# A change to a kernel

A Trainium2 kernel in Tile for eight cores. Each change is traced through the code before it is run; then its result is given, and at the end why.

## The inputs

From the reference program:

~~~python
kernel_name = 'mk_seq_preln_d1_jaxref_r8_d16aee'
_drawn_inputs = setup_float32
def setup_float32(seed: int=0):
    np.random.seed(seed)
    _w = jnp.asarray
    def _L0_attn_setup():
        import jax, jax.numpy as jnp
        import numpy as np
        LN_EPS = 1e-05
        def _phi(x):
            return jax.nn.elu(x) + 1.0
        key = jax.random.key(0)
        ks = jax.random.split(key, 5)
        B, N, D = (4, 1024, 128)
        s = 1.0 / np.sqrt(D)
        return {'H': jax.random.normal(ks[0], (B, N, D), dtype=jnp.float32), 'W_qkv': jax.random.normal(ks[1], (3 * D, D), dtype=jnp.float32) * s, 'b_qkv': jax.random.normal(ks[2], (3 * D,), dtype=jnp.float32) * 0.01, 'W_proj': jax.random.normal(ks[3], (D, D), dtype=jnp.float32) * s, 'b_proj': jax.random.normal(ks[4], (D,), dtype=jnp.float32) * 0.01, 'gamma': jnp.ones((D,), dtype=jnp.float32), 'beta': jnp.zeros((D,), dtype=jnp.float32)}
    _L0_attn_in = _L0_attn_setup()
    def _L0_ffn_setup():
        import jax, jax.numpy as jnp
        import numpy as np
        D_MODEL = 128
        HIDDEN = 512
        N_EXPERTS = 8
        TOP_K = 2
        key = jax.random.key(0)
        k_x, k_r, k_w1, k_w2 = jax.random.split(key, 4)
        x = jax.random.normal(k_x, (2, 128, D_MODEL), dtype=jnp.float32)
        Wr = jax.random.normal(k_r, (D_MODEL, N_EXPERTS), dtype=jnp.float32) * 0.02
        W1 = jax.random.normal(k_w1, (N_EXPERTS, D_MODEL, HIDDEN), dtype=jnp.float32) * 0.02
        W2 = jax.random.normal(k_w2, (N_EXPERTS, HIDDEN, D_MODEL), dtype=jnp.float32) * 0.02
        return {'x': x, 'Wr': Wr, 'W1': W1, 'W2': W2}
    _L0_ffn_in = _L0_ffn_setup()
    _d = {'L0_attn_H': _L0_attn_in['H'], 'L0_attn_W_qkv': _L0_attn_in['W_qkv'], 'L0_attn_b_qkv': _L0_attn_in['b_qkv'], 'L0_attn_W_proj': _L0_attn_in['W_proj'], 'L0_attn_b_proj': _L0_attn_in['b_proj'], 'L0_attn_gamma': _L0_attn_in['gamma'], 'L0_attn_beta': _L0_attn_in['beta'], 'L0_ffn_Wr': _L0_ffn_in['Wr'], 'L0_ffn_W1': _L0_ffn_in['W1'], 'L0_ffn_W2': _L0_ffn_in['W2']}
    _x0 = _d['L0_attn_H']
    _d['L0_attn_H'] = jax.random.normal(jax.random.fold_in(jax.random.key(0), 1), (16, 256, 128), dtype=_x0.dtype)
    del _x0
    return _d
def setup_float32(seed=0):
    import zlib
    import numpy as np
    out = dict(_drawn_inputs(seed))
    spreads = {'L0_attn_gamma': (1.0, 0.2), 'L0_attn_beta': (0.0, 0.1)}
    factors = {'L0_ffn_Wr': 4.756, 'L0_ffn_W1': 4.547, 'L0_ffn_W2': 4.492}
    for name, (base, spread) in spreads.items():
        noise = np.random.default_rng([zlib.crc32(name.encode()), seed]).standard_normal(out[name].shape)
        drawn = base * np.exp(spread * noise) if base else spread * noise
        out[name] = jnp.asarray(drawn.astype(out[name].dtype))
    for name, factor in factors.items():
        out[name] = (out[name] * factor).astype(out[name].dtype)
    return out
def setup_inputs():
    return {k: jnp.asarray(v).astype(jnp.bfloat16) for k, v in setup_float32(0).items()}
~~~

## The kernel

This version passes the check below.

~~~python
import numpy as np
import ml_dtypes
import concourse.tile as tile
import concourse.bass as bass
from concourse import mybir
from concourse.libnrt import PhysicalAddress, get_dma_mask_from_physical, logical_to_physical_core_id
BF = mybir.dt.bfloat16
F32 = mybir.dt.float32
F16 = mybir.dt.float16
I32 = mybir.dt.int32
ALU = mybir.AluOpType
ACT = mybir.ActivationFunctionType
AX = mybir.AxisListType
ET = mybir.EngineType
GROUP = [list(range(8))]
NS = 960
BIG = 12582912.0
def input_shard_spec():
    return {"L0_attn_H": (("core_a", "core_b", "hbm"), None, None)}
def _consts():
    p = np.arange(128)
    ident = np.eye(128)
    cen = ident - 1.0 / 128
    ltri = p[:, None] < p[None, :]
    h_row = p // 8
    h_col = (p // 8 % 4) * 4 + p // 32
    m = h_row[:, None] == h_col[None]
    e = np.arange(8)
    ehx = np.tile(np.concatenate([np.tile(e / 2.0, 4), -0.25 * np.ones(8)])[None], (128, 1))
    cb = np.concatenate([ident, cen, m, ltri, ehx], 1).astype(ml_dtypes.bfloat16)
    sel = np.zeros((128, 128))
    sel[p, p // 64 * 64 + p % 2 * 32 + p % 64 // 2] = 1
    sel = sel.astype(ml_dtypes.bfloat16)
    mha = (p // 8 % 4)[:, None] == np.arange(4)[None]
    slot = p[:, None] + 128 * np.arange(8)[None]
    k = np.arange(7)
    row = np.concatenate([
        64 + 64 * e,
        [0], np.full(8, -BIG - 1),
        (k[:, None] + 6 - e[None]).ravel(),
    ])
    cf = np.concatenate([mha, slot, np.tile(row[None], (128, 1))], 1).astype(np.float32)
    return cb, sel, cf
def kernel(tc, ins, outs):
    nc = tc.nc
    H, Wqkv, bqkv = ins["L0_attn_H"], ins["L0_attn_W_qkv"], ins["L0_attn_b_qkv"]
    Wp, bp = ins["L0_attn_W_proj"], ins["L0_attn_b_proj"]
    gamma, beta = ins["L0_attn_gamma"], ins["L0_attn_beta"]
    Wr, W1, W2 = ins["L0_ffn_Wr"], ins["L0_ffn_W1"], ins["L0_ffn_W2"]
    out = outs[0]
    V, S, G, PE = nc.vector, nc.scalar, nc.gpsimd, nc.tensor
    cb_np, sel_np, cf_np = _consts()
    cbd = nc.inline_tensor(cb_np, name="cbd")
    seld = nc.inline_tensor(sel_np, name="seld")
    cfd = nc.inline_tensor(cf_np, name="cfd")
    with (
        tc.sbuf_pool(name="sb", bufs=1) as sb,
        tc.manual_schedule(engines={ET.PE, ET.SP, ET.Activation, ET.DVE, ET.Pool}),
    ):
        def T(shape, dt, name):
            return sb.tile(shape, dt, name=name)
        S.preload_act_table_set("natural_log_exp_and_others")
        h_sb = T([128, 4, 128], BF, "h_sb")
        for b in range(2):
            nc.sync.dma_start(out=h_sb[b * 64:(b + 1) * 64], in_=H[b].rearrange("(t r) d -> r t d", t=4))
        cb = T([128, 552], BF, "cb")
        nc.sync.dma_start(out=cb[:], in_=cbd[:, :])
        wq_sb = T([128, 3, 128], BF, "wq_sb")
        nc.sync.dma_start(out=wq_sb[:], in_=Wqkv[:, :].rearrange("(s p) c -> p s c", p=128))
        wp_sb = T([128, 128], BF, "wp_sb")
        nc.sync.dma_start(out=wp_sb[:], in_=Wp[:, :])
        wr_sb = T([128, 8], BF, "wr_sb")
        nc.sync.dma_start(out=wr_sb[:], in_=Wr[:, :])
        ga_c = T([128, 1], BF, "ga_c")
        nc.sync.dma_start(out=ga_c[:], in_=gamma[:, None])
        cf = T([128, 85], F32, "cf")
        nc.sync.dma_start(out=cf[:], in_=cfd[:, :])
        be_b = T([128, 128], BF, "be_b")
        nc.sync.dma_start(out=be_b[:], in_=beta[None, :].to_broadcast([128, 128]))
        bp_c = T([128, 1], BF, "bp_c")
        nc.sync.dma_start(out=bp_c[:], in_=bp[:, None])
        be_c = T([128, 1], BF, "be_c")
        nc.sync.dma_start(out=be_c[:], in_=beta[:, None])
        ga_b = T([128, 128], BF, "ga_b")
        nc.sync.dma_start(out=ga_b[:], in_=gamma[None, :].to_broadcast([128, 128]))
        wall = T([128, 2, 8, 512], BF, "wall")
        wo = T([128, 7, 2, 512], BF, "wo")
        sel = T([128, 2, 2, 32], BF, "sel")
        for e in range(8):
            nc.sync.dma_start(out=wall[:, 0, e], in_=W1[e])
        nc.sync.dma_start(out=sel[:], in_=seld[:, :].rearrange("p (a b c) -> p a b c", a=2, b=2))
        for e in range(0, 8, 2):
            nc.sync.dma_start(out=wall[:, 1, e:e + 2].rearrange("p e (c d) -> p (e c) d", c=4), in_=W2[e:e + 2].rearrange("e (c p) d -> p (e c) d", p=128))
        bqz = T([128, 384], BF, "bqz")
        V.memset(bqz[:], 0.0)
        zw = T([128, 512], BF, "zw")
        V.memset(zw[:], 0.0)
        V.memset(bqz[0:2, 0:256], 1.0)
        onesq = T([128, 128], BF, "onesq")
        V.memset(onesq[:], 1.0)
        ones16 = T([128, 128], F16, "ones16")
        V.memset(ones16[:], 1.0)
        vx = T([128, 4, 132], BF, "vx")
        V.memset(vx[:, :, 128:132], 1.0)
        lg = T([128, 4, 9], F32, "lg")
        V.memset(lg[:], -3e38)
        rst = T([128, 4, 9], F32, "rst")
        V.memset(rst[:], 0.0)
        V.memset(rst[:, :, 0:1], -3e38)
        eps = T([128, 1], F32, "eps")
        V.memset(eps[:], 1e-5)
        mone = T([128, 1], F32, "mone")
        V.memset(mone[:], -1.0)
        mo = T([128, 9], F32, "mo")
        V.memset(mo[:], 7.0)
        xg = T([128, 1024], BF, "xg")
        xz = T([128, 4, 128], BF, "xz")
        ysl = T([128, 8, 128], BF, "ysl")
        V.memset(ysl[64:128, 7], 0.0)
        every = [T([128, 8, 256], BF, f"every{a}") for a in range(2)]
        G.dma_start(out=bqz[0:1, 256:384].rearrange("o (hb ha v) -> o hb ha v", hb=4, ha=4),
                    in_=bqkv[256:384].rearrange("(ha hb v) -> hb ha v", hb=4, ha=4)[None])
        G.dma_start(out=bqz[0:1, 0:256], in_=bqkv[None, 0:256])
        ioi = T([128, NS], I32, "ioi")
        G.iota(ioi[:], pattern=[[1, NS]], base=0, channel_multiplier=0)
        iof = T([128, NS], F16, "iof")
        G.tensor_copy(iof[:], ioi[:])
        ident, cen, mask, ltri, ehx = cb[:, 0:128], cb[:, 128:256], cb[:, 256:384], cb[:, 384:512], cb[:, 512:552]
        mha, slot = cf[:, 0:4], cf[:, 4:12]
        thr8, soff, k56 = cf[:, 12:20], cf[:, 20:29], cf[:, 29:85].rearrange("p (k e) -> p k e", k=7)
        with tc.psum_pool(name="ps", bufs=1) as ps:
            def warm(n, tag, cols=256):
                wm = ps.tile([128, 512], F32, name=f"wm{nc.next_id()}", tag=tag)
                for _ in range(n):
                    PE.matmul(wm[:, 0:cols], lhsT=zw[:, 0:128], rhs=zw[:, 0:cols], start=True, stop=True)
            warm(13, "b1")
            HT_ps = ps.tile([128, 512], BF, name="HT_ps", tag="b2")
            for t in range(4):
                PE.transpose(HT_ps[:, t * 128:(t + 1) * 128], h_sb[:, t], ident)
            k_ps = [ps.tile([128, 2, 128], F32, name=f"k_ps{i}", tag=f"b{6 + i}") for i in range(2)]
            for i in range(2):
                PE.matmul(k_ps[i][:], lhsT=onesq[:], rhs=bqz[:, 128:256].unsqueeze(1).to_broadcast([128, 2, 128]), start=True, stop=False)
            wT_ps = ps.tile([128, 384], BF, name="wT_ps", tag="b1")
            for s in range(3):
                PE.transpose(wT_ps[:, s * 128:(s + 1) * 128], wq_sb[:, s], ident)
            wpz = T([128, 4, 128], BF, "wpz")
            wpv = wp_sb[:].rearrange("e (it ig i2 v) -> e it i2 ig v", it=2, ig=4, i2=2)
            def expand(eng, k):
                o, i = wpz[:, k].rearrange("p (a b c) -> p a b c", a=4, b=4), wpv[:, k // 2, k % 2].unsqueeze(2).to_broadcast([128, 4, 4, 8])
                eng.tensor_copy(o, i)
            st1 = T([128, 4, 6], F32, "st1")
            mv1 = T([128, 4, 2], F32, "mv1")
            r1 = T([128, 4], F32, "r1")
            xn = T([128, 4, 128], BF, "xn")
            for i in range(2):
                sl = slice(2 * i, 2 * i + 2)
                for t in (2 * i, 2 * i + 1):
                    V.bn_stats(st1[:, t], h_sb[:, t])
                for t in (2 * i, 2 * i + 1):
                    V.bn_aggr(mv1[:, t], st1[:, t])
                S.activation(r1[:, sl], mv1[:, sl, 1], ACT.Ln, bias=eps[:])
                S.activation(r1[:, sl], r1[:, sl], ACT.Exp, scale=-0.5)
            for k in range(4):
                expand(G, k)
            HT = T([128, 512], BF, "HT")
            for t in range(4):
                V.tensor_scalar(xn[:, t], h_sb[:, t], mv1[:, t, 0:1], r1[:, t:t + 1], op0=ALU.subtract, op1=ALU.mult)
            wT = T([128, 384], BF, "wT")
            S.copy(wT[:, 0:256], wT_ps[:, 0:256])
            S.copy(
                wT[:, 256:384].rearrange("p (hb ha v) -> p ha hb v", hb=4, ha=4),
                wT_ps[:, 256:384].rearrange("p (ha hb v) -> p ha hb v", hb=4, ha=4),
            )
            wc_ps = ps.tile([128, 8], F32, name="wc_ps", tag="b4")
            PE.matmul(wc_ps[:], lhsT=cen, rhs=wr_sb[:], start=True, stop=True)
            wrc = T([128, 8], F32, "wrc")
            S.copy(wrc[:], wc_ps[:])
            wz1_ps = ps.tile([128, 4, 128], F32, name="wz1_ps", tag="b0")
            wzb = T([128, 4, 128], BF, "wzb")
            gaf = T([128, 1], F32, "gaf")
            G.tensor_copy(gaf[:], ga_c[:])
            gm9 = T([128, 9], F32, "gm9")
            G.tensor_scalar(gm9[:, 8:9], gaf[:], 1.0 / 128, None, op0=ALU.mult)
            G.tensor_scalar(gm9[:, 0:8], wrc[:], gaf[:], None, op0=ALU.mult)
            gmb = T([128, 9], BF, "gmb")
            G.tensor_copy(gmb[:], gm9[:])
            gml = T([128, 9], BF, "gml")
            G.tensor_tensor(gml[:], gm9[:], gmb[:], op=ALU.subtract)
            wrh = T([128, 8], BF, "wrh")
            G.tensor_copy(wrh[:], wrc[:])
            wrl = T([128, 8], BF, "wrl")
            G.tensor_tensor(wrl[:], wrc[:], wrh[:], op=ALU.subtract)
            q1 = T([128, 4], F32, "q1")
            G.tensor_scalar(q1[:], r1[:], 1.0, None, op0=ALU.add)
            xT_ps = [ps.tile([128, 256], BF, name=f"xT_ps{i}", tag=f"b{5 - i}") for i in range(2)]
            xT = T([128, 512], BF, "xT")
            for t in range(2):
                PE.transpose(xT_ps[0][:, t * 128:(t + 1) * 128], xn[:, t], ident)
            for k in range(4):
                PE.matmul(wz1_ps[:, k], lhsT=wpz[:, k], rhs=cen, start=True, stop=True)
            for t in range(2):
                PE.transpose(xT_ps[1][:, t * 128:(t + 1) * 128], xn[:, 2 + t], ident)
            S.copy(xT[:, 0:256], xT_ps[0][:])
            V.tensor_copy(xT[:, 256:512], xT_ps[1][:])
            S.copy(wzb[:], wz1_ps[:])
            ek = T([128, 4, 128], BF, "ek")
            kk = T([128, 4, 128], BF, "kk")
            for t in range(4):
                PE.matmul(k_ps[t // 2][:, t % 2], lhsT=xT[:, t * 128:(t + 1) * 128], rhs=wT[:, 128:256], start=False, stop=t % 2 == 1)
            xv = xT[:].rearrange("p (t b r i) -> p b i t r", t=4, b=2, r=4)
            q_ps = [ps.tile([128, 256], F32, name=f"q_ps{b}", tag=f"b{1 - b}") for b in range(2)]
            for b in range(2):
                PE.matmul(q_ps[b][:], lhsT=bqz[:, 0:128], rhs=onesq[:].unsqueeze(1).to_broadcast([128, 2, 128]), start=True, stop=False)
                PE.matmul(q_ps[b][:], lhsT=wT[:, 0:128], rhs=xv[:, b], start=False, stop=True)
            R_ps = ps.tile([128, 9], F32, name="R_ps", tag="b4")
            PE.matmul(R_ps[:], lhsT=cen, rhs=gmb[:], start=True, stop=False)
            PE.matmul(R_ps[:], lhsT=cen, rhs=gml[:], start=False, stop=True)
            Rf = T([128, 9], F32, "Rf")
            Rb = T([128, 9], BF, "Rb")
            Rl = T([128, 9], BF, "Rl")
            v_ps = ps.tile([128, 4, 128], F32, name="v_ps", tag="b3")
            PE.matmul(v_ps[:], lhsT=onesq[:], rhs=bqz[:, 256:384].unsqueeze(1).to_broadcast([128, 4, 128]), start=True, stop=False)
            for t in range(4):
                PE.matmul(v_ps[:, t], lhsT=xT[:, t * 128:(t + 1) * 128], rhs=wT[:, 256:384], start=False, stop=t == 3)
            bsum = T([128, 1], F32, "bsum")
            V.tensor_reduce(bsum[:], be_b[:], axis=AX.X, op=ALU.add)
            wz1 = T([128, 4, 4, 128], BF, "wz1")
            wz3 = T([128, 4, 2, 4, 9], BF, "wz3")
            def masked(dst, src, ha):
                V.tensor_scalar(dst[:, ha], src, mha[:, ha:ha + 1], None, op0=ALU.mult)
            masked(wz1, wzb[:], 2)
            eqq = T([128, 512], BF, "eqq")
            qT = T([128, 512], BF, "qT")
            for i in range(2):
                sl = slice(2 * i, 2 * i + 2)
                S.activation(ek[:, sl], k_ps[i][:], ACT.Exp, bias=mone[:])
                V.scalar_tensor_tensor(kk[:, sl], k_ps[i][:], 1.0, ek[:, sl], op0=ALU.max, op1=ALU.min)
            for b in range(2):
                sl = slice(b * 256, b * 256 + 256)
                S.activation(eqq[:, sl], q_ps[b][:], ACT.Exp, bias=mone[:])
            S.copy(vx[:, :, 0:128], v_ps[:])
            S.copy(Rf[:], R_ps[:])
            S.copy(Rb[:], R_ps[:])
            S.copy(HT[:], HT_ps[:])
            g_ps = [ps.tile([128, 132], F32, name=f"g_ps{b}", tag=f"b{5 - b}") for b in range(2)]
            k1_ps = [ps.tile([128, 1], F32, name=f"k1_ps{b}", tag=f"b{6 + b}") for b in range(2)]
            for t in range(4):
                for b in range(2):
                    PE.matmul(k1_ps[b][:], lhsT=kk[b * 64:(b + 1) * 64, t], rhs=vx[b * 64:(b + 1) * 64, t, 128:129], start=t == 0, stop=t == 3)
            mhab = T([128, 4], BF, "mhab")
            G.tensor_copy(mhab[:], mha)
            G.tensor_tensor(wz1[:, 0], wzb[:], mhab[:, 0:1].unsqueeze(2).to_broadcast([128, 4, 128]), op=ALU.mult)
            kden = T([128, 2, 128], BF, "kden")
            kvbd = T([128, 2, 128], BF, "kvbd")
            for b in range(2):
                sl = slice(b * 256, b * 256 + 256)
                V.scalar_tensor_tensor(qT[:, sl], q_ps[b][:], 1.0, eqq[:, sl], op0=ALU.max, op1=ALU.min)
                V.tensor_scalar(kden[:, b], mask, k1_ps[b][:], None, op0=ALU.mult)
            D_ps = ps.tile([128, 2, 2, 2, 4, 16], F32, name="D_ps", tag="b6")
            U_ps = ps.tile([128, 2, 2, 2, 4, 16], F32, name="U_ps", tag="b7")
            qv = qT[:].rearrange("p (b it ig i2 j) -> p b ig it i2 j", b=2, it=2, ig=4, i2=2)
            def heads(dst, w_, b):
                for hb in range(4):
                    for ig in range(4):
                        PE.matmul(dst[ig * 32:ig * 32 + 32, :, :, b, hb, :], lhsT=w_[:, b, hb * 32:hb * 32 + 32], rhs=qv[:, b, ig],
                                  start=True, stop=True)
            heads(D_ps, kden, 0)
            for t in range(4):
                for b in range(2):
                    PE.matmul(g_ps[b][:, 0:128], lhsT=kk[b * 64:(b + 1) * 64, t], rhs=vx[b * 64:(b + 1) * 64, t, 0:128], start=t == 0, stop=t == 3)
            heads(D_ps, kden, 1)
            G.tensor_tensor(Rl[:], Rf[:], Rb[:], op=ALU.subtract)
            mix = ps.tile([128, 76], F32, name="mix", tag="b1")
            wz3_ps, lb_ps = mix[:, 0:36].rearrange("p (k c) -> p k c", k=4), mix[:, 36:76].rearrange("p (k c) -> p k c", k=5)
            for k in range(4):
                PE.matmul(wz3_ps[:, k], lhsT=wpz[:, k], rhs=Rb[:], start=True, stop=False)
                PE.matmul(wz3_ps[:, k], lhsT=wpz[:, k], rhs=Rl[:], start=False, stop=True)
            for t in range(4):
                for n, r in enumerate((wrh, wrl)):
                    PE.matmul(lb_ps[:, t], lhsT=HT[:, t * 128:(t + 1) * 128], rhs=r[:], start=n == 0, stop=n == 1)
            for n, r in enumerate((wrh, wrl)):
                PE.matmul(lb_ps[:, 4], lhsT=be_c[:].to_broadcast([128, 128]), rhs=r[:], start=n == 0, stop=n == 1)
            for b in range(2):
                V.tensor_tensor(kvbd[:, b], g_ps[b][:, 0:128], mask, op=ALU.mult)
            Dh = D_ps[:].rearrange("p it i2 b hb j -> p it (i2 b hb j)")
            Uh = U_ps[:].rearrange("p it i2 b hb j -> p it (i2 b hb j)")
            rinv = T([128, 2, 256], F32, "rinv")
            oT = T([128, 4, 128], BF, "oT")
            for it in range(2):
                S.activation(rinv[:, it], Dh[:, it], ACT.Ln)
            for it in range(2):
                S.activation(rinv[:, it], rinv[:, it], ACT.Exp, scale=-1.0)
            for b in range(2):
                heads(U_ps, kvbd, b)
            P1 = [ps.tile([128, 2, 128], F32, name=f"P1{i}", tag=f"b{4 * i}") for i in range(2)]
            bpl = bp_c[:].to_broadcast([128, 128])
            for i in range(2):
                PE.matmul(P1[i][:], lhsT=bpl, rhs=cen.unsqueeze(1).to_broadcast([128, 2, 128]), start=True, stop=False)
            lgb = T([128, 4, 8], F32, "lgb")
            wz3b = T([128, 2, 36], BF, "wz3b")
            masked(wz1, wzb[:], 3)
            masked(wz1, wzb[:], 1)
            V.tensor_copy(wz3b[:, 0], mix[:, 0:36])
            V.tensor_tensor(lgb[:], lb_ps[:, 0:4], q1[:].unsqueeze(2).to_broadcast([128, 4, 8]), op=ALU.mult)
            V.tensor_tensor(wz3b[:, 1], mix[:, 0:36], wz3b[:, 0], op=ALU.subtract)
            for it in range(2):
                V.scalar_tensor_tensor(oT[:, 2 * it:2 * it + 2].rearrange("p a b -> p (a b)"), rinv[:, it], 1e6, Uh[:, it], op0=ALU.min, op1=ALU.mult)
            V.tensor_tensor(lgb[:], lgb[:], lb_ps[:, 4].unsqueeze(1).to_broadcast([128, 4, 8]), op=ALU.add)
            for ha in range(4):
                S.activation(wz3[:, ha].rearrange("p l k c -> p (l k c)"), wz3b[:].rearrange("p l c -> p (l c)"), ACT.Copy, scale=mha[:, ha:ha + 1])
            base = T([128, 4, 128], F32, "base")
            G.tensor_tensor(base[:], h_sb[:], mv1[:, :, 0:1].to_broadcast([128, 4, 128]), op=ALU.subtract)
            G.tensor_tensor(base[:], base[:], q1[:].unsqueeze(2).to_broadcast([128, 4, 128]), op=ALU.mult)
            bmean = T([128, 1], F32, "bmean")
            G.tensor_scalar(bmean[:], bsum[:], 1.0 / 128, None, op0=ALU.mult)
            bcen = T([128, 128], F32, "bcen")
            G.tensor_scalar(bcen[:], be_b[:], bmean[:], None, op0=ALU.subtract)
            G.tensor_tensor(base[:], base[:], bcen[:].unsqueeze(1).to_broadcast([128, 4, 128]), op=ALU.add)
            mub = T([128, 4], F32, "mub")
            G.tensor_scalar(mub[:], mv1[:, :, 0], bmean[:], None, op0=ALU.add)
            P3 = ps.tile([128, 4, 9], F32, name="P3", tag="b3")
            for n, r in enumerate((Rb[:], Rl[:])):
                PE.matmul(P3[:], lhsT=bpl, rhs=r.unsqueeze(1).to_broadcast([128, 4, 9]), start=n == 0, stop=False)
            for ks, i in (((0, 1), 1), ((0, 1), 0), ((2, 3), 1), ((2, 3), 0)):
                for k in ks:
                    PE.matmul(P1[i][:], lhsT=oT[:, k], rhs=wz1[:, 2 * i:2 * i + 2, k], start=False, stop=k == 3)
            st2 = T([128, 2, 6], F32, "st2")
            mv2 = T([128, 4, 2], F32, "mv2")
            junk = T([128, 4, 129], BF, "junk")
            r2 = T([128, 4], F32, "r2")
            g1 = T([128, 4, 128], F32, "g1")
            for t in range(2):
                V.bn_stats(st2[:, t], P1[1][:, t])
            for t in range(2):
                V.bn_aggr(mv2[:, 2 + t], st2[:, t])
            warm(2, "b5")
            for hl in range(2):
                for k in range(4):
                    PE.matmul(P3[:], lhsT=oT[:, k], rhs=wz3[:, :, hl, k], start=False, stop=hl == 1 and k == 3)
            for t in range(2):
                S.activation(junk[:, t, 0:128], P1[0][:, t], ACT.Square, scale=128 ** -0.5, accum_out=mv2[:, t, 1:2])
            S.activation(r2[:], mv2[:, :, 1], ACT.Ln, bias=eps[:])
            S.activation(r2[:], r2[:], ACT.Exp, scale=-0.5)
            def gammas(i):
                V.tensor_tensor(g1[:, 2 * i:2 * i + 2], P1[i][:], ga_b[:].unsqueeze(1).to_broadcast([128, 2, 128]), op=ALU.mult)
            gammas(1)
            gammas(0)
            lgv = lg[:, :, 1:9]
            V.tensor_tensor(lgv, P3[:, :, 0:8], r2[:].unsqueeze(2).to_broadcast([128, 4, 8]), op=ALU.mult)
            mu = T([128, 4], F32, "mu")
            V.tensor_tensor(mu[:], P3[:, :, 8], r2[:], op=ALU.mult)
            V.tensor_tensor(lgv, lgv, lgb[:], op=ALU.add)
            seen = T([128, 4, 9], F32, "seen")
            V.tensor_tensor_scan(seen[:].rearrange("p a b -> p (a b)"), rst[:].rearrange("p a b -> p (a b)"), lg[:].rearrange("p a b -> p (a b)"), 0.0, op0=ALU.add, op1=ALU.max)
            m1 = seen[:, :, 8]
            eq = T([128, 4, 9], F32, "eq")
            V.tensor_tensor(eq[:], seen[:], m1.unsqueeze(2).to_broadcast([128, 4, 9]), op=ALU.is_equal)
            oh = T([128, 4, 8], BF, "oh")
            V.tensor_tensor(oh[:], eq[:, :, 1:9], eq[:, :, 0:8], op=ALU.subtract)
            t1 = T([128, 2, 128], F32, "t1")
            xs = T([128, 4, 128], F32, "xs")
            xm = T([128, 4, 128], F32, "xm")
            xc = T([128, 4, 128], BF, "xc")
            ss3 = T([128, 4], F32, "ss3")
            r3 = T([128, 4], F32, "r3")
            me = T([128, 4], F32, "me")
            for t in (2, 3):
                S.activation(t1[:, t - 2], g1[:, t], ACT.Copy, scale=r2[:, t:t + 1])
                G.tensor_tensor(xs[:, t], t1[:, t - 2], base[:, t], op=ALU.add)
            for t in (0, 1):
                V.scalar_tensor_tensor(xs[:, t], g1[:, t], r2[:, t:t + 1], base[:, t], op0=ALU.mult, op1=ALU.add)
            G.tensor_tensor(me[:], mu[:], mu[:], op=ALU.mult)
            G.tensor_tensor(xm[:, 2], xs[:, 2], mu[:, 2:3].to_broadcast([128, 128]), op=ALU.subtract)
            for t in (2, 3, 0, 1):
                S.activation(junk[:, t, 0:128], xs[:, t], ACT.Square, scale=128 ** -0.5, accum_out=ss3[:, t:t + 1])
            G.tensor_tensor(ss3[:], ss3[:], me[:], op=ALU.subtract)
            G.tensor_tensor(xm[:, 0:2], xs[:, 0:2], mu[:, 0:2].unsqueeze(2).to_broadcast([128, 2, 128]), op=ALU.subtract)
            S.activation(r3[:], ss3[:], ACT.Ln, bias=eps[:])
            S.activation(r3[:], r3[:], ACT.Exp, scale=-0.5)
            S.activation(xc[:, 2], xm[:, 2], ACT.Copy, scale=r3[:, 2:3])
            G.tensor_tensor(xc[:, 0:2], xm[:, 0:2], r3[:, 0:2].unsqueeze(2).to_broadcast([128, 2, 128]), op=ALU.mult)
            S.preload_act_table_set("gelu_and_others")
        with tc.psum_pool(name="fps", bufs=1, reuse_waits="tile") as fp:
            def warm(n, tag, cols=256):
                wm = fp.tile([128, 512], F32, name=f"wm{nc.next_id()}", tag=tag)
                for _ in range(n):
                    PE.matmul(wm[:, 0:cols], lhsT=zw[:, 0:128], rhs=zw[:, 0:cols], start=True, stop=True)
            warm(8, "rk")
            rk = fp.tile([128, 5, 8], F32, name="rk", tag="rk")
            PE.matmul(rk[:].rearrange("p a b -> p (a b)"), lhsT=onesq[:], rhs=ehx, start=True, stop=False)
            for u in range(4):
                PE.matmul(rk[:, u + 1:5], lhsT=onesq[:], rhs=oh[:, u].unsqueeze(1).to_broadcast([128, 4 - u, 8]), start=False, stop=False)
            PE.matmul(rk[:, 0:4], lhsT=ltri, rhs=oh[:], start=False, stop=True)
            warm(8, "pr")
            V.tensor_scalar(mo[:, 1:9], rk[:, 4], 0.9985 / 64, BIG, op0=ALU.mult, op1=ALU.add)
            ge = T([128, 4, 8], F32, "ge")
            V.tensor_tensor(ge[:], rk[:, 0:4], thr8.unsqueeze(1).to_broadcast([128, 4, 8]), op=ALU.is_ge)
            cum = T([128, 9], F32, "cum")
            V.tensor_tensor_scan(cum[:], soff, mo[:], 0.0, op0=ALU.add, op1=ALU.add)
            V.tensor_tensor(ge[:], ge[:], oh[:], op=ALU.mult)
            ro = T([128, 4, 16], F32, "ro")
            V.tensor_tensor(ro[:, :, 0:8], rk[:, 0:4], oh[:], op=ALU.mult)
            V.scalar_tensor_tensor(ro[:, :, 8:16], cum[:, 0:8].unsqueeze(1).to_broadcast([128, 4, 8]), 64.0, ge[:], op0=ALU.mult, op1=ALU.mult)
            le = T([128, 7, 8], F32, "le")
            V.tensor_tensor(le[:], cum[:, 1:9].unsqueeze(1).to_broadcast([128, 7, 8]), k56, op=ALU.is_le)
            pos = T([128, 4], F32, "pos")
            V.tensor_reduce(pos[:], ro[:], axis=AX.X, op=ALU.add)
            eoff = T([128, 7], F32, "eoff")
            V.tensor_reduce(eoff[:], le[:], axis=AX.X, op=ALU.add)
            eoi = T([128, 7], I32, "eoi")
            V.tensor_scalar(eoi[:], eoff[:], 7.0, None, op0=ALU.min)
            dg = T([128, 4, 128], F16, "dg")
            for t in range(2):
                G.tensor_tensor(dg[:, t], ident, pos[:, t:t + 1].to_broadcast([128, 128]), op=ALU.mult)
            for k in (0, 2, 1, 4, 3, 6, 5):
                if k in (2, 4, 6):
                    reg = nc.sync.value_load(eoi[0:1, k:k + 1], min_val=0, max_val=7)
                    nc.sync.dma_start(out=wo[:, k].unsqueeze(2), in_=wall[:, :, bass.ds(reg, 1)])
                else:
                    reg = G.value_load(eoi[0:1, k:k + 1], min_val=0, max_val=7)
                    G.tensor_copy(wo[:, k].unsqueeze(2), wall[:, :, bass.ds(reg, 1)])
            G.tensor_tensor(xz[:], xs[:], mub[:].unsqueeze(2).to_broadcast([128, 4, 128]), op=ALU.add)
            P_ = [T([128, NS], BF, f"P{t}") for t in range(4)]
            part = (slice(0, 256), slice(256, 512), slice(512, NS))
            xg_ps = [fp.tile([128, p_.stop - p_.start], F32, name=f"xg_ps{i}", tag=("x0", "x1", "y0")[i]) for i, p_ in enumerate(part)]
            def w(layer, tl, c):
                return wall[:, layer, tl, c * 128:c * 128 + 128] if tl < 8 else wo[:, tl - 8, layer, c * 128:c * 128 + 128]
            h_ps, hT = {}, {}
            def layer1(pr):
                n = 2 if pr < 7 else 1
                h_ps[pr] = fp.tile([128, 4, 128], F32, name=f"h_ps{pr}", tag="h", bufs=2)
                hT[pr] = T([128, 4, 128], BF, f"hT{pr}")
                for q in range(n):
                    for c in range(4):
                        PE.matmul(h_ps[pr][:, c, q * 64:q * 64 + 64], lhsT=w(0, 2 * pr + q, c), rhs=xg[:, pr * 128 + q * 64:pr * 128 + q * 64 + 64], start=True, stop=True)
                S.activation(hT[pr][:, :, 0:64 * n], h_ps[pr][:, :, 0:64 * n], ACT.Gelu)
            def layer2(pr0):
                y_ps = fp.tile([128, 2, 128], F32, name=f"y_ps{pr0}", tag=f"x{pr0 // 2 % 2}")
                for i, pr in enumerate((pr0, pr0 + 1)):
                    n = 2 if pr < 7 else 1
                    for c in range(4):
                        for q in range(n):
                            PE.matmul(y_ps[q * 64:q * 64 + 64, i], lhsT=hT[pr][:, c, q * 64:q * 64 + 64], rhs=w(1, 2 * pr + q, c), start=c == 0, stop=c == 3)
                if pr0 < 6:
                    V.tensor_copy(ysl[:, pr0:pr0 + 2], y_ps[:])
                else:
                    V.tensor_copy(ysl[:, 6], y_ps[:, 0])
                    V.tensor_copy(ysl[0:64, 7], y_ps[0:64, 1])
            def scatter(i):
                for t in (2, 3, 0, 1):
                    V.tensor_scalar(P_[t][:, part[i]], iof[:, part[i]], pos[:, t:t + 1], None, op0=ALU.is_equal)
            def gather(i, eng):
                for n, t in enumerate((2, 0, 1, 3)):
                    PE.matmul(xg_ps[i][:], lhsT=xc[:, t], rhs=P_[t][:, part[i]], start=n == 0, stop=n == 3)
                (eng.copy if eng is S else eng.tensor_copy)(xg[:, part[i]], xg_ps[i][:])
            PT = [T([128, 512], BF, f"PT{s}") for s in range(8)]
            def perm(pr):
                V.tensor_scalar(PT[pr][:], prow[:], slot[:, pr:pr + 1], None, op0=ALU.is_equal)
            def unsort(pr, halves=(0, 1)):
                for a in halves:
                    for s in range(2):
                        PE.matmul(out_ps[2 * a + s][:], lhsT=PT[pr][:, a * 256 + s:a * 256 + 256:2], rhs=ysl[:, pr], start=pr == 0, stop=pr == 7)
            scatter(0)
            V.tensor_scalar(xc[:, 3], xs[:, 3], mu[:, 3:4], r3[:, 3:4], op0=ALU.subtract, op1=ALU.mult)
            scatter(1)
            gather(0, V)
            gather(1, S)
            layer1(0)
            layer1(1)
            for t in (2, 3):
                V.tensor_scalar(dg[:, t], ident, pos[:, t:t + 1], None, op0=ALU.mult)
            scatter(2)
            pr_ps = fp.tile([128, 2, 4, 64], F32, name="pr_ps", tag="pr")
            prow = T([128, 512], F16, "prow")
            for t in range(4):
                PE.matmul(pr_ps[:, :, t, :], lhsT=ones16[:], rhs=dg[:, t], start=True, stop=True)
            lg2 = T([128, 4, 8], F32, "lg2")
            V.scalar_tensor_tensor(lg2[:], oh[:], -1e30, lgv, op0=ALU.mult, op1=ALU.add)
            m2 = T([128, 4], F32, "m2")
            V.tensor_reduce(m2[:], lg2[:], axis=AX.X, op=ALU.max)
            z = T([128, 4], F32, "z")
            V.tensor_tensor(z[:], m1, m2[:], op=ALU.subtract)
            V.tensor_tensor(z[:], z[:], r3[:], op=ALU.mult)
            gather(2, V)
            S.copy(prow[:], pr_ps[:].rearrange("p b t r -> p (b t r)"))
            zb = T([128, 4], BF, "zb")
            zp = T([128, 4], F32, "zp")
            X = T([128, 4, 128], F32, "X")
            layer1(2)
            layer1(3)
            perm(0)
            perm(1)
            layer2(0)
            layer1(4)
            layer1(5)
            S.activation(z[:], z[:], ACT.Tanh, scale=0.5)
            perm(2)
            perm(3)
            layer2(2)
            V.tensor_scalar(zb[:], z[:], 0.5, 0.5, op0=ALU.mult, op1=ALU.add)
            out_ps = [fp.tile([128, 128], F32, name=f"out_ps{t}", tag=g) for t, g in enumerate(("rk", "pr", "sp", "y0"))]
            unsort(0, (0,))
            unsort(1, (0,))
            perm(4)
            perm(5)
            layer1(6)
            layer1(7)
            unsort(2, (0,))
            unsort(3, (0,))
            layer2(4)
            perm(6)
            perm(7)
            zp_ps = fp.tile([128, 4], F32, name="zp_ps", tag="h", bufs=2)
            X_ps = fp.tile([128, 4, 128], F32, name="X_ps", tag="h", bufs=2)
            for k in range(4):
                for t in range(4):
                    PE.matmul(X_ps[t * 32:t * 32 + 32, k], lhsT=sel[:, k // 2, k % 2], rhs=xz[:, t], start=True, stop=True)
            for k in range(4):
                for t in range(4):
                    PE.matmul(zp_ps[t * 32:t * 32 + 32, k:k + 1], lhsT=sel[:, k // 2, k % 2], rhs=zb[:, t:t + 1], start=True, stop=True)
            S.copy(X[:], X_ps[:])
            S.copy(zp[:], zp_ps[:])
            layer2(6)
            for pr in (4, 5):
                unsort(pr, (0,))
            for pr in range(3):
                unsort(pr, (1,))
            for pr in (6, 7):
                unsort(pr, (0,))
            for pr in range(3, 8):
                unsort(pr, (1,))
            res = [T([128, 2, 128], BF, f"res{a}") for a in range(2)]
            for k in range(4):
                V.scalar_tensor_tensor(res[k // 2][:, k % 2], out_ps[k][:], zp[:, k:k + 1], X[:, k], op0=ALU.mult, op1=ALU.add)
            pieces = [(0, slice(0, 64)), (0, slice(64, 128)), (1, slice(0, 128))]
            with tc.collective(replica_groups=GROUP, shared_outs=[e[:] for e in every], sems=3) as cc:
                for arm in tc.SwitchCoreId([ET.Pool], n=256):
                    rank = arm.logical % 8
                    me = arm.pa.phys
                    route = []
                    for r in range(8):
                        src = logical_to_physical_core_id(arm.logical - rank + r, arm.node_id_4, trn_type="TRN2")
                        dst = logical_to_physical_core_id(arm.logical - rank, arm.node_id_4, trn_type="TRN2")
                        route.append((src, dst, get_dma_mask_from_physical(src, dst)))
                    src, dst, mask = route[rank]
                    assert src == me, (src, me)
                    to = PhysicalAddress.from_phys(dst, node_id=arm.node_id_4)
                    for k, (b, rows) in enumerate(pieces):
                        cc.remote_dma(every[b][rows, rank], res[b][rows].rearrange("p s d -> p (s d)"), remote_sem=cc.sems[k],
                                      pid=to.pnc, routing_id=to.rid, dma_engine_mask=mask)
                    if rank == 0:
                        for k, (b, rows) in enumerate(pieces):
                            cc.wait_inc(cc.sems[k], sum(bin(m).count("1") for _, _, m in route), acquire=[every[b][rows]])
            ov = out.rearrange("(r b) (y s) d -> b y r (s d)", r=8, b=2, s=2)
            with tc.If(nc.partition_id() == 0):
                for k, (b, rows) in enumerate(pieces):
                    (nc.scalar if k % 2 else nc.sync).dma_start(out=ov[b, rows], in_=every[b][rows])
~~~

## The check

Each version is built for the chip and then run in the instruction-level simulator with its race detector on. The run must end, and the outputs must be finite and agree with the reference within bounds. A version can fail by a data race, a semaphore race, a deadlock, NaN or inf, wrong values, a read of memory that it has not written, or a refusal by the build. The simulator fills memory that was never written with NaN and refuses most reads of bytes that still belong to an earlier tile. Tile gives a tile its slot at its first write; tiles of one tag take their slots in the order in which the code first writes them, while other ready work may be reordered; a deadlock over slots is found when the kernel is built. The race detector takes semaphore waits and drains, with what follows from them, as order. Queue order serves between TensorE's matmuls and transposes, except in the row-tile case below; on another engine it does not order a compute instruction's write after an earlier compute instruction's read, whatever the distance. It also counts as data races, when nothing orders them, two engines on one PSUM bank and 32-partition quadrant, reads included; two matmuls from different row tiles of one tiling mode into one bank and quadrant; and two Pool instructions in which different Q7 cores both read or both write the same 16 partitions, the cores being counted from each operand's start partition. A wait on an engine's compute instruction covers its earlier compute instructions. Most reads of SBUF or PSUM bytes last written under another tensor's name are refused, padding included.

## Change 1, to the kernel above

~~~diff
--- before.py
+++ after.py
@@ -86,8 +86,8 @@
         wall = T([128, 2, 8, 512], BF, "wall")
         wo = T([128, 7, 2, 512], BF, "wo")
         sel = T([128, 2, 2, 32], BF, "sel")
-        for e in range(8):
-            nc.sync.dma_start(out=wall[:, 0, e], in_=W1[e])
+        for e in range(0, 8, 2):
+            nc.sync.dma_start(out=wall[:, 0, e:e + 2], in_=W1[e:e + 2].rearrange("e p c -> p e c"))
         nc.sync.dma_start(out=sel[:], in_=seld[:, :].rearrange("p (a b c) -> p a b c", a=2, b=2))
         for e in range(0, 8, 2):
             nc.sync.dma_start(out=wall[:, 1, e:e + 2].rearrange("p e (c d) -> p (e c) d", c=4), in_=W2[e:e + 2].rearrange("e (c p) d -> p (e c) d", p=128))
@@ -270,6 +270,23 @@
                     PE.matmul(g_ps[b][:, 0:128], lhsT=kk[b * 64:(b + 1) * 64, t], rhs=vx[b * 64:(b + 1) * 64, t, 0:128], start=t == 0, stop=t == 3)
             heads(D_ps, kden, 1)
             G.tensor_tensor(Rl[:], Rf[:], Rb[:], op=ALU.subtract)
+            Dh = D_ps[:].rearrange("p it i2 b hb j -> p it (i2 b hb j)")
+            Uh = U_ps[:].rearrange("p it i2 b hb j -> p it (i2 b hb j)")
+            rinv = T([128, 2, 256], F32, "rinv")
+            oT = T([128, 4, 128], BF, "oT")
+            for ha in (3, 1):
+                S.activation(wz1[:, ha], wzb[:], ACT.Copy, scale=mha[:, ha:ha + 1])
+            for b in range(2):
+                V.tensor_tensor(kvbd[:, b], g_ps[b][:, 0:128], mask, op=ALU.mult)
+            for it in range(2):
+                V.reciprocal(rinv[:, it], Dh[:, it])
+            P1 = [ps.tile([128, 2, 128], F32, name="P11", tag="b4")] + [ps.tile([128, 1, 128], F32, name=f"P10{t}", tag=f"b{5 * t}") for t in range(2)]
+            P1 = [(P1[1], [0]), (P1[2], [1]), (P1[0], [2, 3])]
+            bpl = bp_c[:].to_broadcast([128, 128])
+            for d, ts in P1:
+                PE.matmul(d[:], lhsT=bpl, rhs=cen.unsqueeze(1).to_broadcast([128, len(ts), 128]), start=True, stop=False)
+            for b in range(2):
+                heads(U_ps, kvbd, b)
             mix = ps.tile([128, 76], F32, name="mix", tag="b1")
             wz3_ps, lb_ps = mix[:, 0:36].rearrange("p (k c) -> p k c", k=4), mix[:, 36:76].rearrange("p (k c) -> p k c", k=5)
             for k in range(4):
@@ -280,34 +297,16 @@
                     PE.matmul(lb_ps[:, t], lhsT=HT[:, t * 128:(t + 1) * 128], rhs=r[:], start=n == 0, stop=n == 1)
             for n, r in enumerate((wrh, wrl)):
                 PE.matmul(lb_ps[:, 4], lhsT=be_c[:].to_broadcast([128, 128]), rhs=r[:], start=n == 0, stop=n == 1)
-            for b in range(2):
-                V.tensor_tensor(kvbd[:, b], g_ps[b][:, 0:128], mask, op=ALU.mult)
-            Dh = D_ps[:].rearrange("p it i2 b hb j -> p it (i2 b hb j)")
-            Uh = U_ps[:].rearrange("p it i2 b hb j -> p it (i2 b hb j)")
-            rinv = T([128, 2, 256], F32, "rinv")
-            oT = T([128, 4, 128], BF, "oT")
-            for it in range(2):
-                S.activation(rinv[:, it], Dh[:, it], ACT.Ln)
-            for it in range(2):
-                S.activation(rinv[:, it], rinv[:, it], ACT.Exp, scale=-1.0)
-            for b in range(2):
-                heads(U_ps, kvbd, b)
-            P1 = [ps.tile([128, 2, 128], F32, name=f"P1{i}", tag=f"b{4 * i}") for i in range(2)]
-            bpl = bp_c[:].to_broadcast([128, 128])
-            for i in range(2):
-                PE.matmul(P1[i][:], lhsT=bpl, rhs=cen.unsqueeze(1).to_broadcast([128, 2, 128]), start=True, stop=False)
             lgb = T([128, 4, 8], F32, "lgb")
             wz3b = T([128, 2, 36], BF, "wz3b")
-            masked(wz1, wzb[:], 3)
-            masked(wz1, wzb[:], 1)
+            for it in range(2):
+                V.scalar_tensor_tensor(oT[:, 2 * it:2 * it + 2].rearrange("p a b -> p (a b)"), rinv[:, it], 1e6, Uh[:, it], op0=ALU.min, op1=ALU.mult)
             V.tensor_copy(wz3b[:, 0], mix[:, 0:36])
             V.tensor_tensor(lgb[:], lb_ps[:, 0:4], q1[:].unsqueeze(2).to_broadcast([128, 4, 8]), op=ALU.mult)
             V.tensor_tensor(wz3b[:, 1], mix[:, 0:36], wz3b[:, 0], op=ALU.subtract)
-            for it in range(2):
-                V.scalar_tensor_tensor(oT[:, 2 * it:2 * it + 2].rearrange("p a b -> p (a b)"), rinv[:, it], 1e6, Uh[:, it], op0=ALU.min, op1=ALU.mult)
             V.tensor_tensor(lgb[:], lgb[:], lb_ps[:, 4].unsqueeze(1).to_broadcast([128, 4, 8]), op=ALU.add)
-            for ha in range(4):
-                S.activation(wz3[:, ha].rearrange("p l k c -> p (l k c)"), wz3b[:].rearrange("p l c -> p (l c)"), ACT.Copy, scale=mha[:, ha:ha + 1])
+            V.tensor_tensor(wz3[:].rearrange("p a l k c -> p a (l k c)"), wz3b[:].rearrange("p l c -> p (l c)").unsqueeze(1).to_broadcast([128, 4, 72]),
+                            mhab[:].unsqueeze(2).to_broadcast([128, 4, 72]), op=ALU.mult)
             base = T([128, 4, 128], F32, "base")
             G.tensor_tensor(base[:], h_sb[:], mv1[:, :, 0:1].to_broadcast([128, 4, 128]), op=ALU.subtract)
             G.tensor_tensor(base[:], base[:], q1[:].unsqueeze(2).to_broadcast([128, 4, 128]), op=ALU.mult)
@@ -321,30 +320,30 @@
             P3 = ps.tile([128, 4, 9], F32, name="P3", tag="b3")
             for n, r in enumerate((Rb[:], Rl[:])):
                 PE.matmul(P3[:], lhsT=bpl, rhs=r.unsqueeze(1).to_broadcast([128, 4, 9]), start=n == 0, stop=False)
-            for ks, i in (((0, 1), 1), ((0, 1), 0), ((2, 3), 1), ((2, 3), 0)):
-                for k in ks:
-                    PE.matmul(P1[i][:], lhsT=oT[:, k], rhs=wz1[:, 2 * i:2 * i + 2, k], start=False, stop=k == 3)
+            for ks in ((0, 1), (2, 3)):
+                for i in (2, 0, 1):
+                    d, ts = P1[i]
+                    for k in ks:
+                        PE.matmul(d[:], lhsT=oT[:, k], rhs=wz1[:, ts[0]:ts[-1] + 1, k], start=False, stop=k == 3)
             st2 = T([128, 2, 6], F32, "st2")
             mv2 = T([128, 4, 2], F32, "mv2")
             junk = T([128, 4, 129], BF, "junk")
             r2 = T([128, 4], F32, "r2")
             g1 = T([128, 4, 128], F32, "g1")
             for t in range(2):
-                V.bn_stats(st2[:, t], P1[1][:, t])
+                V.bn_stats(st2[:, t], P1[2][0][:, t])
             for t in range(2):
                 V.bn_aggr(mv2[:, 2 + t], st2[:, t])
-            warm(2, "b5")
+            warm(2, "b2")
             for hl in range(2):
                 for k in range(4):
                     PE.matmul(P3[:], lhsT=oT[:, k], rhs=wz3[:, :, hl, k], start=False, stop=hl == 1 and k == 3)
             for t in range(2):
-                S.activation(junk[:, t, 0:128], P1[0][:, t], ACT.Square, scale=128 ** -0.5, accum_out=mv2[:, t, 1:2])
+                S.activation(junk[:, t, 0:128], P1[t][0][:, 0], ACT.Square, scale=128 ** -0.5, accum_out=mv2[:, t, 1:2])
             S.activation(r2[:], mv2[:, :, 1], ACT.Ln, bias=eps[:])
             S.activation(r2[:], r2[:], ACT.Exp, scale=-0.5)
-            def gammas(i):
-                V.tensor_tensor(g1[:, 2 * i:2 * i + 2], P1[i][:], ga_b[:].unsqueeze(1).to_broadcast([128, 2, 128]), op=ALU.mult)
-            gammas(1)
-            gammas(0)
+            for d, ts in (P1[2], P1[0], P1[1]):
+                V.tensor_tensor(g1[:, ts[0]:ts[-1] + 1], d[:], ga_b[:].unsqueeze(1).to_broadcast([128, len(ts), 128]), op=ALU.mult)
             lgv = lg[:, :, 1:9]
             V.tensor_tensor(lgv, P3[:, :, 0:8], r2[:].unsqueeze(2).to_broadcast([128, 4, 8]), op=ALU.mult)
             mu = T([128, 4], F32, "mu")
@@ -352,32 +351,33 @@
             V.tensor_tensor(lgv, lgv, lgb[:], op=ALU.add)
             seen = T([128, 4, 9], F32, "seen")
             V.tensor_tensor_scan(seen[:].rearrange("p a b -> p (a b)"), rst[:].rearrange("p a b -> p (a b)"), lg[:].rearrange("p a b -> p (a b)"), 0.0, op0=ALU.add, op1=ALU.max)
+            xs = T([128, 4, 128], F32, "xs")
+            V.scalar_tensor_tensor(xs[:, 3], g1[:, 3], r2[:, 3:4], base[:, 3], op0=ALU.mult, op1=ALU.add)
             m1 = seen[:, :, 8]
             eq = T([128, 4, 9], F32, "eq")
             V.tensor_tensor(eq[:], seen[:], m1.unsqueeze(2).to_broadcast([128, 4, 9]), op=ALU.is_equal)
             oh = T([128, 4, 8], BF, "oh")
             V.tensor_tensor(oh[:], eq[:, :, 1:9], eq[:, :, 0:8], op=ALU.subtract)
-            t1 = T([128, 2, 128], F32, "t1")
-            xs = T([128, 4, 128], F32, "xs")
+            t1 = T([128, 128], F32, "t1")
             xm = T([128, 4, 128], F32, "xm")
             xc = T([128, 4, 128], BF, "xc")
             ss3 = T([128, 4], F32, "ss3")
             r3 = T([128, 4], F32, "r3")
             me = T([128, 4], F32, "me")
-            for t in (2, 3):
-                S.activation(t1[:, t - 2], g1[:, t], ACT.Copy, scale=r2[:, t:t + 1])
-                G.tensor_tensor(xs[:, t], t1[:, t - 2], base[:, t], op=ALU.add)
+            S.activation(t1[:], g1[:, 2], ACT.Copy, scale=r2[:, 2:3])
+            G.tensor_tensor(xs[:, 2], t1[:], base[:, 2], op=ALU.add)
             for t in (0, 1):
                 V.scalar_tensor_tensor(xs[:, t], g1[:, t], r2[:, t:t + 1], base[:, t], op0=ALU.mult, op1=ALU.add)
             G.tensor_tensor(me[:], mu[:], mu[:], op=ALU.mult)
-            G.tensor_tensor(xm[:, 2], xs[:, 2], mu[:, 2:3].to_broadcast([128, 128]), op=ALU.subtract)
-            for t in (2, 3, 0, 1):
+            G.tensor_tensor(xm[:, 2:4], xs[:, 2:4], mu[:, 2:4].unsqueeze(2).to_broadcast([128, 2, 128]), op=ALU.subtract)
+            for t in (3, 2, 0, 1):
                 S.activation(junk[:, t, 0:128], xs[:, t], ACT.Square, scale=128 ** -0.5, accum_out=ss3[:, t:t + 1])
             G.tensor_tensor(ss3[:], ss3[:], me[:], op=ALU.subtract)
             G.tensor_tensor(xm[:, 0:2], xs[:, 0:2], mu[:, 0:2].unsqueeze(2).to_broadcast([128, 2, 128]), op=ALU.subtract)
             S.activation(r3[:], ss3[:], ACT.Ln, bias=eps[:])
             S.activation(r3[:], r3[:], ACT.Exp, scale=-0.5)
-            S.activation(xc[:, 2], xm[:, 2], ACT.Copy, scale=r3[:, 2:3])
+            for t in (2, 3):
+                S.activation(xc[:, t], xm[:, t], ACT.Copy, scale=r3[:, t:t + 1])
             G.tensor_tensor(xc[:, 0:2], xm[:, 0:2], r3[:, 0:2].unsqueeze(2).to_broadcast([128, 2, 128]), op=ALU.mult)
             S.preload_act_table_set("gelu_and_others")
         with tc.psum_pool(name="fps", bufs=1, reuse_waits="tile") as fp:
@@ -446,11 +446,11 @@
                 else:
                     V.tensor_copy(ysl[:, 6], y_ps[:, 0])
                     V.tensor_copy(ysl[0:64, 7], y_ps[0:64, 1])
-            def scatter(i):
-                for t in (2, 3, 0, 1):
+            def scatter(i, ts=(2, 3, 0, 1)):
+                for t in ts:
                     V.tensor_scalar(P_[t][:, part[i]], iof[:, part[i]], pos[:, t:t + 1], None, op0=ALU.is_equal)
             def gather(i, eng):
-                for n, t in enumerate((2, 0, 1, 3)):
+                for n, t in enumerate((2, 3, 0, 1)):
                     PE.matmul(xg_ps[i][:], lhsT=xc[:, t], rhs=P_[t][:, part[i]], start=n == 0, stop=n == 3)
                 (eng.copy if eng is S else eng.tensor_copy)(xg[:, part[i]], xg_ps[i][:])
             PT = [T([128, 512], BF, f"PT{s}") for s in range(8)]
@@ -461,9 +461,9 @@
                     for s in range(2):
                         PE.matmul(out_ps[2 * a + s][:], lhsT=PT[pr][:, a * 256 + s:a * 256 + 256:2], rhs=ysl[:, pr], start=pr == 0, stop=pr == 7)
             scatter(0)
-            V.tensor_scalar(xc[:, 3], xs[:, 3], mu[:, 3:4], r3[:, 3:4], op0=ALU.subtract, op1=ALU.mult)
-            scatter(1)
+            scatter(1, (2, 3))
             gather(0, V)
+            scatter(1, (0, 1))
             gather(1, S)
             layer1(0)
             layer1(1)
@@ -546,12 +546,15 @@
                     assert src == me, (src, me)
                     to = PhysicalAddress.from_phys(dst, node_id=arm.node_id_4)
                     for k, (b, rows) in enumerate(pieces):
-                        cc.remote_dma(every[b][rows, rank], res[b][rows].rearrange("p s d -> p (s d)"), remote_sem=cc.sems[k],
+                        n = 256 if rank else 16
+                        cc.remote_dma(every[b][rows, rank, 0:n], res[b][rows].rearrange("p s d -> p (s d)")[:, 0:n], remote_sem=cc.sems[k],
                                       pid=to.pnc, routing_id=to.rid, dma_engine_mask=mask)
                     if rank == 0:
                         for k, (b, rows) in enumerate(pieces):
                             cc.wait_inc(cc.sems[k], sum(bin(m).count("1") for _, _, m in route), acquire=[every[b][rows]])
             ov = out.rearrange("(r b) (y s) d -> b y r (s d)", r=8, b=2, s=2)
             with tc.If(nc.partition_id() == 0):
+                for b, eng in ((0, nc.sync), (1, nc.scalar)):
+                    eng.dma_start(out=ov[b, :, 0], in_=res[b][:].rearrange("p s d -> p (s d)"))
                 for k, (b, rows) in enumerate(pieces):
-                    (nc.scalar if k % 2 else nc.sync).dma_start(out=ov[b, rows], in_=every[b][rows])
+                    (nc.scalar if k % 2 else nc.sync).dma_start(out=ov[b, rows, 1:8], in_=every[b][rows, 1:8])
~~~

### Trace

1. Hunks in the diff's order.
- W1 load: four DMAs of two experts each into `wall[:, 0, e:e + 2]`.
- Moved block: `Dh`, `Uh`, `rinv`, `oT` and `kvbd` come earlier. `wz1[:, 3]` and `wz1[:, 1]` go to ScalarE. `V.reciprocal` replaces Ln/Exp. P1 becomes three tiles in b4, b0 and b5. P1's bias matmuls and `heads(U_ps, ...)` now precede `mix`.
- Old block removed: `oT` is computed before `wz3b`, and `wz3` becomes one VectorE multiply with `mhab`.
- P1 accumulation, statistics and gammas go over the three tiles; `warm` moves from b5 to b2.
- `xs[:, 3]` goes to VectorE, `t1` shrinks, `xm[:, 2:4]` is on Pool, `xc[:, 3]` on ScalarE.
- `scatter` gains `ts`; `gather` order is 2,3,0,1; the old `xc[:, 3]` write is removed and scatter(1) is split.
- Collective: rank 0 sends 16 columns to itself. The output takes r=0 from `res` and r=1..7 from `every`.

2. W1. `W1[e:e + 2].rearrange("e p c -> p e c")` is [128,2,512]; the destination for e=0, 2, 4, 6 is [128,2,512]. All eight experts are covered, the innermost run is 1 KiB, and dim 0 of the SBUF side is partitions. Closed.

3. Do P1's new banks free in time, or is there a slot cycle? The tiles are first written by the loop over `P1`, in the order b0 (`P100`), b5 (`P101`), b4 (`P11`).
- b0 last held `q_ps[1]` (tag `b{1 - b}`, b=1), whose readers are the `eqq` Exp and the `qT` max/min, both earlier.
- b5 last held `g_ps[0]` and b4 held `g_ps[1]`. Their reader is `V.tensor_tensor(kvbd[:, b], g_ps[b][:, 0:128], mask, ...)`, which the diff also moves above the bias matmuls.
- VectorE reaches `kvbd` after `kden`; it needs the `g_ps` matmuls, which TensorE issues before `heads(D_ps, kden, 1)`, itself before the bias.

No wait points backwards, so there is no cycle. The move of `kvbd` closes it.

4. Row tiles: `g_ps[b]` is written from partitions `b*64..`, a 64-row tile, and the next writer of b5 and b4 is a 128-row matmul. The P1 write waits for VectorE's `kvbd`, which waits for the `g_ps` matmuls. The same chain holds in b7: `k1_ps[1]` (row tile 64) is read by `kden[:, 1]`, and the U heads take the bank after that. Ordered.

5. Flags. Each P1 tile owns a bank, so its `start=True` bias clears only its own bits; the Trainium skill's PSUM page gives the zero region as one 2 KiB bank times the quadrants written. `heads(U_ps)` uses b7, `mix` b1 and P3 b3. In `mix`, each group finishes before the next `start=True`, as its loops show; a completed group's data survives a bit clear. Accumulation trips: ks=(0,1): tiles 2, 0, 1 take k=0,1; ks=(2,3): the same tiles take k=2,3, with `stop` at 3. For `ts=[0]` the rhs is `wz1[:, 0:1, k]`, [128,1,128], matching d. For [2,3] it is `wz1[:, 2:4, k]`. Closed.

6. Who writes `wz1`? ha=2: VectorE's earlier `masked`; ha=0: Pool; ha=3, 1: the new ScalarE Copies with `scale=mha[:, ha:ha + 1]`, an fp32 [128,1] operand. All four precede the first use. Copy stands in every table set per the ScalarE page, and set `natural_log_exp` is active. Closed.

7. `V.reciprocal(rinv[:, it], Dh[:, it])`: one PSUM input, fp32 SBUF output. Can D be zero? `kk` and `qT` are min(max(x+1,1), exp(x)), strictly positive, and `kden` keeps one head's eight rows, so D is a sum of positive products. All 512 columns times 128 partitions of D_ps are written: hb 0..3, ig 0..3, b 0..1. `rinv` is finite. ScalarE no longer reads D_ps, so only VectorE and TensorE share that tile. The `oT` multiply has only `Uh` in PSUM. Closed.

8. `wz3`: output "p a (l k c)" is [128,4,72]; `wz3b` flattens to 72 and broadcasts over a; `mhab` [128,4] broadcasts over 72. `mhab` is written by `G.tensor_copy(mhab[:], mha)` before this point. Multiplying by 0 or 1 is exact in bf16, so the values equal those of the old Copies. All inputs start at partition 0.

9. Statistics. `P1[2][0]` is `P11` with t=2,3, so `mv2[:, 2 + t]` is right. ScalarE's Square reads `P1[t][0][:, 0]` for t=0,1 into `mv2[:, t, 1:2]`. Is there a bank collision, since VectorE's g1 multiply also reads b0 and b5? Both touch the same tile, and Tile serializes two engines on one bank of one tensor, so the multiplies wait for Squares. Those Squares depend on no later VectorE work; no cycle. g1 slices 2:4, 0:1 and 1:2 cover 0..3. Closed.

10. `warm(2, "b2")`: b2 held `HT_ps`, read by `S.copy(HT[:], HT_ps[:])` long before. Leaving it on b5 would have hit the live `P101`; b2 has no later tenant in this pool. The later pool's `rk` still follows all TensorE work here and waits for VectorE's reads, which need nothing from `rk`. Closed.

11. LayerNorm tail. `xs[:, 3]` on VectorE needs g1, r2 and `base`; `base` is earlier on Pool. Pool's `xs[:, 2]` needs ScalarE's `t1`, which needs g1 and r2. `xm[:, 2:4]` on Pool needs VectorE's `xs[:, 3]`, placed after the scan, and `mu`. ScalarE's Squares in order 3,2,0,1 fill all of `ss3`; then Pool subtracts `me`, ScalarE makes `r3`, and `xc[:, 2]` and `xc[:, 3]` follow. Each arrow points back in the code. Values: (xs-mu)*r3, as the removed line gave. All Pool operands start at partition 0, so no two Q7 cores meet on one partition group.

12. Does the removed `xc[:, 3]` write leave gather without it? `for t in (2, 3): S.activation(xc[:, t], ...)` writes it under the same tile. Scatter: part 0 for four t; part 1 for 2,3; `gather(0, V)` uses part 0 only; then part 1 for 0,1; `gather(1, S)` follows. VectorE's `xg` copy waits on TensorE's gather 0, which needs only scatter(0) and `xc`, so the split cannot lock. `xg_ps` starts at n=0 and stops at n=3, one bank each.

13. Collective. For rank 1..7, n=256 as before. For rank 0, n=16: both sides are [64,16] or [128,16], with dim 0 unchanged. Does the semaphore count still match? The wait sums `bin(m).count("1")` over all eight masks; rank 0 still issues its three DMAs with its mask. Its mask is unchanged, so the increments stay. Increment or wait ordering is untouched.

14. Does any output read touch `every[:, 0, 16:256]`, now unwritten? `every[b][rows, 1:8]` starts at 1; the acquire only declares the range. Rank 0's part comes from `res[b]`, written by VectorE for k=0..3 under that name, and Tile orders the DMA on it. `ov[b, :, 0]` is [128,256] and `ov[b, rows, 1:8]` is [rows,7,256]: disjoint and together complete. `partition_id() == 0` holds batches 0 and 1, which are r=0. Remote sends only read `res`. Closed.

15. No fault is left standing. The riskiest new accesses are the shortened self-send, closed by `every[b][rows, 1:8]` with `res` for r=0, and P1 in b5, closed by the earlier `kvbd` and the warm in b2. The forecast is that the version passes, with remaining doubt on `remote_dma`'s unseen handling of a 32-byte row.

Verdict before the run: it passes the check (chance of passing: 87 in 100).

### Result

The version passed the check.

## Why change 1 passed

A near version deadlocked:

~~~text
concourse.bass_interp.DeadlockException: Deadlock detected!
Tile P101_377 (needed by I-379, InstMatmult from kernel.py::285) is waiting for a slot of tag 'b5' of pool 'ps' (bufs=1); all of that tag's slots are held by g_ps0_305.
If the tiles on a line above must be live at the same time, raise bufs= for their tag or give some of them another tag.
Core 0, ins I-380, InstMatmult from kernel.py::285 deadlocked waiting for instruction I-379, InstMatmult from kernel.py::285 to start in instruction I-380
Core 0, ins I-381, InstMatmult from kernel.py::265 deadlocked waiting for instruction I-380, InstMatmult from kernel.py::285 to start in instruction I-381
[cut]
~~~

From that version to this one:

~~~diff
--- before.py
+++ after.py
@@ -277,4 +277,6 @@
             for ha in (3, 1):
                 S.activation(wz1[:, ha], wzb[:], ACT.Copy, scale=mha[:, ha:ha + 1])
+            for b in range(2):
+                V.tensor_tensor(kvbd[:, b], g_ps[b][:, 0:128], mask, op=ALU.mult)
             for it in range(2):
                 V.reciprocal(rinv[:, it], Dh[:, it])
@@ -296,6 +298,4 @@
             for n, r in enumerate((wrh, wrl)):
                 PE.matmul(lb_ps[:, 4], lhsT=be_c[:].to_broadcast([128, 128]), rhs=r[:], start=n == 0, stop=n == 1)
-            for b in range(2):
-                V.tensor_tensor(kvbd[:, b], g_ps[b][:, 0:128], mask, op=ALU.mult)
             lgb = T([128, 4, 8], F32, "lgb")
             wz3b = T([128, 2, 36], BF, "wz3b")
~~~

The riskiest spot is the new P1 tiles taking banks that the `g_ps` tiles still hold. `P100`, `P101` and `P11` take `b0`, `b5` and `b4`; `g_ps[0]` sits in `b5` and `g_ps[1]` in `b4`, each with one slot. Their last reader is `V.tensor_tensor(kvbd[:, b], g_ps[b][:, 0:128], mask, op=ALU.mult)`. Here that line stands above the bias matmuls `PE.matmul(d[:], lhsT=bpl, ...)`, so both slots are released by work that needs nothing later from TensorE.

The near version differs only in leaving those two lines below the `lb_ps` matmuls. Its message says `P101_377`, needed by I-379, waits for `b5`, held by `g_ps0_305`; I-380 and I-381 wait behind it. The release of `g_ps` then depends on a line written below the bias and below `heads(U_ps, kvbd, b)`. There the U heads read `kvbd` above the lines that write it, so the `kvbd` multiply is a write after their read and must wait for them. The U heads stand behind the bias matmuls in TensorE's queue, and the bias for `P101` waits for that same multiply to release `g_ps[0]`, so the loop is closed. The printed part of the message shows the TensorE side; the wait of `kvbd` on the U heads is read from the code.

The rule, that a tag's slot is granted at first write only once its holder is released, comes from the check's text and the message.

The trace in hindsight. Step 3 decided it: it named `b5` and `b4`, their `g_ps` holders and the `kvbd` reader, and closed on the move. Step 10 also saw the tags rightly.

Step 4 stands too: `k1_ps[1]` has tag `b7`, `kden[:, 1]` reads it, and the U heads take the bank after that.

Step 13 rested on a guess about how `remote_dma` sets its count for 16 columns. The result settles that doubt for the simulator: the run ended with no race. The reciprocal, the b2 warm and the `every` read are settled likewise; a chip run is not shown.

To carry over. When PSUM tiles are moved earlier into single-slot tags under a manual schedule, check that the last reader of each tag's present holder is written before the new tile's first write and needs nothing issued after it.
